# A change to a kernel

A Trainium2 kernel in Tile for eight cores. Each change is traced through the code before it is run; then its result is given, and at the end why.

## The inputs

From the reference program:

~~~python
kernel_name = 'mk_seq_postln_d1_jaxref_r8_ce12b5'
_drawn_inputs = setup_float32
def setup_float32(seed: int=0):
    np.random.seed(seed)
    _w = jnp.asarray
    def _L0_attn_setup():
        import jax, jax.numpy as jnp
        import numpy as np
        LN_EPS = 1e-05
        DENOM_EPS = 1e-06
        NUM_HEADS = 16
        def _layer_norm(x, gamma, beta):
            mu = jnp.mean(x, axis=-1, keepdims=True)
            var = jnp.mean(jnp.square(x - mu), axis=-1, keepdims=True)
            return (x - mu) * jax.lax.rsqrt(var + LN_EPS) * gamma + beta
        key = jax.random.key(0)
        k1, k2, k3 = jax.random.split(key, 3)
        B, L, D = (4, 512, 128)
        x = jax.random.normal(k1, (B, L, D), dtype=jnp.float32)
        gamma = jnp.ones((D,), dtype=jnp.float32)
        beta = jnp.zeros((D,), dtype=jnp.float32)
        Wqkv = jax.random.normal(k2, (D, 3 * D), dtype=jnp.float32) / np.sqrt(D)
        Wout = jax.random.normal(k3, (D, D), dtype=jnp.float32) / np.sqrt(D)
        return {'x': x, 'gamma': gamma, 'beta': beta, 'Wqkv': Wqkv, 'Wout': Wout}
    _L0_attn_in = _L0_attn_setup()
    def _L0_ffn_setup():
        import jax, jax.numpy as jnp
        import numpy as np
        B, S, D, E, F = (2, 256, 128, 14, 256)
        key = jax.random.key(0)
        k = jax.random.split(key, 4)
        h = jax.random.normal(k[0], (B, S, D), dtype=jnp.float32)
        router_w = jax.random.normal(k[1], (D, E), dtype=jnp.float32) * 0.02
        w1 = jax.random.uniform(k[2], (E, D, F), dtype=jnp.float32, minval=-1.0, maxval=1.0) * float(np.sqrt(6.0 / D))
        w2 = jax.random.uniform(k[3], (E, F, D), dtype=jnp.float32, minval=-1.0, maxval=1.0) * float(np.sqrt(6.0 / F))
        b1 = jnp.zeros((E, F), dtype=jnp.float32)
        b2 = jnp.zeros((E, D), dtype=jnp.float32)
        return {'h': h, 'router_w': router_w, 'w1': w1, 'b1': b1, 'w2': w2, 'b2': b2}
    _L0_ffn_in = _L0_ffn_setup()
    _d = {'L0_attn_x': _L0_attn_in['x'], 'L0_attn_gamma': _L0_attn_in['gamma'], 'L0_attn_beta': _L0_attn_in['beta'], 'L0_attn_Wqkv': _L0_attn_in['Wqkv'], 'L0_attn_Wout': _L0_attn_in['Wout'], 'L0_ffn_router_w': _L0_ffn_in['router_w'], 'L0_ffn_w1': _L0_ffn_in['w1'], 'L0_ffn_b1': _L0_ffn_in['b1'], 'L0_ffn_w2': _L0_ffn_in['w2'], 'L0_ffn_b2': _L0_ffn_in['b2']}
    _x0 = _d['L0_attn_x']
    _d['L0_attn_x'] = jax.random.normal(jax.random.fold_in(jax.random.key(0), 1), (2, 1024, 128), dtype=_x0.dtype)
    del _x0
    return _d
def setup_float32(seed=0):
    import zlib
    import numpy as np
    out = dict(_drawn_inputs(seed))
    spreads = {'L0_attn_gamma': (1.0, 0.6),
     'L0_attn_beta': (0.0, 0.1),
     'L0_ffn_b1': (0.0, 0.784),
     'L0_ffn_b2': (0.0, 0.769)}
    factors = {}
    for name, (base, spread) in spreads.items():
        noise = np.random.default_rng([zlib.crc32(name.encode()), seed]).standard_normal(out[name].shape)
        drawn = base * np.exp(spread * noise) if base else spread * noise
        out[name] = jnp.asarray(drawn.astype(out[name].dtype))
    for name, factor in factors.items():
        out[name] = (out[name] * factor).astype(out[name].dtype)
    return out
def setup_inputs():
    return {k: jnp.asarray(v).astype(jnp.bfloat16) for k, v in setup_float32(0).items()}
~~~

## The kernel

This version passes the check below.

~~~python
import numpy as np
from contextlib import ExitStack
from concourse import mybir, bass
from concourse.libnrt import logical_to_physical_core_id, get_dma_mask_from_physical, PhysicalAddress
ACT = mybir.ActivationFunctionType
ALU = mybir.AluOpType
X = mybir.AxisListType.X
bf = mybir.dt.bfloat16
f32 = mybir.dt.float32
E, F, D, H, HD = 14, 256, 128, 16, 8
L = D - 1
W = (11, 1, 1, 0, 0, 1, 0, 8, 2)
def input_shard_spec():
    return {"L0_attn_x": ("core_a", ("core_b", "hbm"), None)}
def kernel(tc, ins, outs):
    nc = tc.nc
    x = ins["L0_attn_x"][:, :, :]
    gamma = ins["L0_attn_gamma"][:]
    beta = ins["L0_attn_beta"][:]
    wqkv = ins["L0_attn_Wqkv"][:, :]
    wout = ins["L0_attn_Wout"][:, :]
    wr = ins["L0_ffn_router_w"][:, :]
    w1 = ins["L0_ffn_w1"][:, :, :]
    b1 = ins["L0_ffn_b1"][:, :]
    w2 = ins["L0_ffn_w2"][:, :, :]
    b2 = ins["L0_ffn_b2"][:, :]
    out = outs[0][:, :, :]
    stack = ExitStack()
    G = [list(range(8))]
    V, S, T, GP = nc.vector, nc.scalar, nc.tensor, nc.gpsimd
    with (
        tc.sbuf_pool(name="sb", bufs=1) as P,
        tc.sbuf_pool(name="hidp", bufs=12) as HP,
        tc.psum_pool(name="ps", bufs=1) as PS,
        tc.manual_schedule(),
    ):
        def sb(shape, dt, name):
            return P.tile(shape, dt, name=name)
        def bank(b, name, n=128, dt=f32):
            return PS.tile([128, n], dt, name=name, offset=2048 * b)
        xb = sb([128, 2, D], bf, "xb")
        wq_s = sb([128, 3 * D], bf, "wq_s")
        wg = sb([128, 3 * D], bf, "wg")
        gam = sb([128, 1], bf, "gam")
        bet = sb([128, 1], bf, "bet")
        wo_s = sb([128, D], bf, "wo_s")
        w1raw = sb([128, E, F], bf, "w1raw")
        w1p = sb([128, E, F], bf, "w1p")
        w2s = sb([128, E, 2, D], bf, "w2s")
        wr_s = sb([128, E], bf, "wr_s")
        b2_s = sb([128, D], bf, "b2_s")
        GP.memset(b2_s[:], 0.0)
        nc.sync.dma_start(out=xb[:, 0, :], in_=x[0, 0:128, :])
        nc.sync.dma_start(out=xb[:, 1, :], in_=x[0, 128:256, :])
        nc.sync.dma_start(out=wq_s[:], in_=wqkv)
        nc.sync.dma_start(out=gam[:], in_=gamma.unsqueeze(1), allow_slow_non_contiguous=True)
        nc.sync.dma_start(out=bet[:], in_=beta.unsqueeze(1), allow_slow_non_contiguous=True)
        S.preload_act_table_set("natural_log_exp_and_others")
        def load_w1(a, b):
            nc.sync.dma_start(out=w1raw[:, a:b, :], in_=w1[a:b].rearrange("e d f -> d e f"))
        load_w1(0, 4)
        load_w1(4, 8)
        nc.sync.dma_start(out=wo_s[:], in_=wout)
        nc.sync.dma_start(out=wr_s[:], in_=wr)
        load_w1(8, E)
        nc.sync.dma_start(out=w1p[L:D, :, :], in_=b1.unsqueeze(0))
        nc.sync.dma_start(out=b2_s[0:E, :], in_=b2)
        ident = sb([128, 128], bf, "ident")
        GP.memset(ident[:], 0.0)
        GP.affine_select(out=ident[:], in_=ident[:], compare_op=ALU.not_equal, fill=1.0, base=0,
                         pattern=[[-1, 128]], channel_multiplier=1)
        m16 = sb([128, H], f32, "m16")
        GP.memset(m16[:], 1.0)
        GP.affine_select(out=m16[:], in_=m16[:], compare_op=ALU.is_ge, fill=0.0, base=0,
                         pattern=[[-HD, H]], channel_multiplier=1)
        GP.affine_select(out=m16[:], in_=m16[:], compare_op=ALU.is_ge, fill=0.0, base=HD - 1,
                         pattern=[[HD, H]], channel_multiplier=-1)
        cm = sb([128, 128], bf, "cm")
        GP.affine_select(out=cm[:], in_=ident[:], compare_op=ALU.not_equal, fill=-1.0, base=-L,
                         pattern=[[0, 128]], channel_multiplier=1)
        GP.affine_select(out=cm[:], in_=cm[:], compare_op=ALU.not_equal, fill=0.0, base=-2 * L,
                         pattern=[[1, 128]], channel_multiplier=1)
        dmy = sb([128, 256], bf, "dmy")
        V.memset(dmy[:], 0.0)
        pd = bank(5, "pd", 256)
        def warm(n):
            for _ in range(n):
                T.matmul(pd[:], lhsT=dmy[:, 0:128], rhs=dmy[:], start=True, stop=True)
        ones = sb([1, 256], bf, "ones")
        V.memset(ones[:], 1.0)
        neg1 = sb([128, 1], f32, "neg1")
        V.memset(neg1[:], -1.0)
        epsln = sb([128, 1], f32, "epsln")
        V.memset(epsln[:], 1e-5)
        va = [sb([128, H, HD + 1], bf, f"va{j}") for j in range(2)]
        yT = [sb([128, 128], bf, f"yT{j}") for j in range(2)]
        for j in range(2):
            V.memset(va[j][:, :, HD:HD + 1], 1.0)
            V.memset(yT[j][96:128, :], 1.0)
        ident2 = sb([128, 128], bf, "ident2")
        V.tensor_scalar(out=ident2[:], in0=ident[:], scalar1=2.0, scalar2=None, op0=ALU.mult)
        vpid = V.partition_id()
        spid = nc.sync.partition_id()
        kva = sb([128, 8, 4, 9], bf, "kva")
        xstack = ExitStack()
        xch = xstack.enter_context(tc.collective(replica_groups=G, shared_outs=[kva[:]], sems=1))
        GP.tensor_tensor(out=wg[:], in0=wq_s[:], in1=gam[:].to_broadcast([128, 3 * D]), op=ALU.mult)
        epsd = sb([128, 128], bf, "epsd")
        GP.memset(epsd[:], 0.0)
        left = np.float32(1e-6)
        for r in range(3):
            part = np.float32(np.asarray([left]).view(np.uint32)[0:1].__and__(np.uint32(0xFFFF0000)).view(np.float32)[0])
            GP.memset(epsd[32 * r:32 * r + 1, :], float(part))
            left = np.float32(left - part)
        onesd = sb([128, 256], bf, "onesd")
        GP.memset(onesd[:], 1.0)
        pT = [bank(6 + j, f"pT{j}", 128, bf) for j in range(2)]
        pv = [bank(j, f"pv{j}") for j in range(2)]
        pk = [bank(2 + j, f"pk{j}") for j in range(2)]
        pq = bank(4, "pq", 256)
        T.matmul(pq[:], lhsT=ones[:, 0:128], rhs=ones[:], start=True, stop=False)
        warm(W[0])
        st1 = sb([128, 2, 6], f32, "st1")
        mv1 = sb([128, 2, 2], f32, "mv1")
        rs1 = sb([128, 2], f32, "rs1")
        xc = [sb([128, D], bf, f"xc{j}") for j in range(2)]
        for j in range(2):
            V.bn_stats(out=st1[:, j, :], in_=xb[:, j, :])
            V.bn_aggr(out=mv1[:, j, :], in_=st1[:, j, :])
            S.activation(out=rs1[:, j:j + 1], in_=mv1[:, j, 1:2], func=ACT.Ln, bias=epsln[:])
            S.activation(out=rs1[:, j:j + 1], in_=rs1[:, j:j + 1], func=ACT.Exp, scale=-0.5)
        for j in range(2):
            V.tensor_scalar(out=xc[j][:], in0=xb[:, j, :], scalar1=mv1[:, j, 0:1], scalar2=None, op0=ALU.subtract)
        zed = sb([128, 1024], bf, "zed")
        gat = [nc.dram_tensor(f"gat{j}", [8, 128, 128], bf) for j in range(2)]
        pio = sb([128, 1], f32, "pio")
        nmh = sb([128, 2], bf, "nmh")
        nml = sb([128, 2], bf, "nml")
        nmd = sb([128, 2], f32, "nmd")
        woc = sb([128, D], bf, "woc")
        stw = sb([128, 6], f32, "stw")
        mvw = sb([128, 2], f32, "mvw")
        xh = [sb([128, D], bf, f"xh{j}") for j in range(2)]
        xnT = [sb([128, 128], bf, f"xnT{j}") for j in range(2)]
        def beta_mm(j, kv):
            p, c = (pk, D) if kv == "k" else (pv, 2 * D)
            T.matmul(p[j][:], lhsT=bet[:].to_broadcast([128, 128]), rhs=wq_s[:, c:c + D], start=True, stop=False)
        for j in range(2):
            V.tensor_scalar(out=xh[j][:], in0=xc[j][:], scalar1=rs1[:, j:j + 1], scalar2=None, op0=ALU.mult)
            T.transpose(pT[j][:], xh[j][:], ident[:])
            if j == 0:
                beta_mm(0, "k")
                beta_mm(0, "v")
        beta_mm(1, "k")
        for j in range(2):
            V.tensor_copy(xnT[j][:], pT[j][:])
        for j in range(2):
            T.matmul(pk[j][:], lhsT=xnT[j][:], rhs=wg[:, D:2 * D], start=False, stop=True)
            T.matmul(pv[j][:], lhsT=xnT[j][:], rhs=wg[:, 2 * D:3 * D], start=False, stop=True)
            if j == 0:
                beta_mm(1, "v")
        T.matmul(pq[:], lhsT=wq_s[:, 0:D], rhs=bet[:].to_broadcast([128, 256]), start=False, stop=False)
        for j in range(2):
            T.matmul(pq[:, j * 128:(j + 1) * 128], lhsT=wg[:, 0:D], rhs=xnT[j][:], start=False, stop=(j == 1))
        pws = {}
        def center(h, b):
            pws[h] = bank(b, f"pw{h}", 512)
            T.matmul(pws[h][:], lhsT=cm[:], rhs=w1raw[:, 2 * h:2 * h + 2, :].rearrange("p e f -> p (e f)"), start=True, stop=True)
        def center_out(eng, h):
            o, i = w1p[0:L, 2 * h:2 * h + 2, :], pws[h][0:L, :].rearrange("p (e f) -> p e f", e=2)
            if eng is S:
                S.activation(out=o, in_=i, func=ACT.Copy)
            else:
                V.tensor_copy(o, i)
        ek = [sb([128, D], bf, f"ek{j}") for j in range(2)]
        ks = [sb([128, D], bf, f"ks{j}") for j in range(2)]
        def vh(j):
            return pv[j][:].rearrange("p (h e) -> p h e", h=H)
        rk = [sb([128, D], bf, f"rk{j}") for j in range(2)]
        for j in range(2):
            S.activation(out=ek[j][:], in_=pk[j][:], func=ACT.Exp)
            S.activation(out=va[j][:, :, 0:HD], in_=vh(j), func=ACT.Copy)
            V.tensor_scalar(out=rk[j][:], in0=pk[j][:], scalar1=0.0, scalar2=None, op0=ALU.max)
            V.tensor_scalar(out=ks[j][:], in0=ek[j][:], scalar1=1.0, scalar2=None, op0=ALU.min)
        center(0, 6)
        pkk = bank(2, "pkk", 36)
        parts = [(rk, 0), (ks, 0), (rk, 1), (ks, 1)]
        for i, (kk, j) in enumerate(parts):
            for g in range(4):
                T.matmul(pkk[32 * g:32 * g + 32, :], lhsT=kk[j][:, 32 * g:32 * g + 32], rhs=va[j][:, 4 * g:4 * g + 4, :],
                         start=(i == 0), stop=(i == 3))
        center(1, 7)
        center(2, 0)
        center(3, 1)
        kvc = sb([128, 36], bf, "kvc")
        V.bn_stats(out=stw[:], in_=wo_s[:])
        V.tensor_copy(kvc[:], pkk[:])
        inc = xch.remote_dma_broadcast_einops(kva[:].rearrange("p r a e -> p r (a e)"), kvc[:],
                                              remote_sem=xch.sems[0], repeat="R p f -> S p R f")
        xch.wait_inc(xch.sems[0], inc, acquire=[kva[:]])
        xstack.close()
        V.memset(w2s[0:1, :, 0, 0:1], 0.0)
        V.bn_aggr(out=mvw[:], in_=stw[:])
        nc.sync.dma_start(out=w2s[:, 0:7], in_=w2[0:7].rearrange("e (p c) d -> p e c d", c=2))
        GP.tensor_scalar(out=nmh[:], in0=mv1[:, :, 0], scalar1=-1.0, scalar2=None, op0=ALU.mult)
        GP.tensor_tensor(out=nmd[:], in0=mv1[:, :, 0], in1=nmh[:], op=ALU.add)
        GP.tensor_scalar(out=nml[:], in0=nmd[:], scalar1=-1.0, scalar2=None, op0=ALU.mult)
        GP.tensor_tensor(out=woc[:], in0=wo_s[:], in1=mvw[:, 0:1].to_broadcast([128, D]), op=ALU.subtract)
        GP.memset(zed[:], 0.0)
        GP.iota(pio[:], pattern=[[0, 1]], base=0, channel_multiplier=1, allow_small_or_imprecise_dtypes=True)
        iob = sb([128, E, 128], bf, "iob")
        GP.iota(iob[:], pattern=[[1, E], [0, 128]], base=0, channel_multiplier=0, allow_small_or_imprecise_dtypes=True)
        for j in range(2):
            nc.sync.dma_start(out=gat[j][:, :, :].flatten().rearrange("(p f) -> p f", p=128), in_=zed[:])
        nc.sync.dma_start(out=w2s[:, 7:14], in_=w2[7:14].rearrange("e (p c) d -> p e c d", c=2))
        eq = sb([128, 256], bf, "eq")
        qT = sb([128, 256], bf, "qT")
        S.activation(out=eq[:], in_=pq[:], func=ACT.Exp, bias=neg1[:])
        center_out(S, 0)
        V.scalar_tensor_tensor(out=qT[:], in0=eq[:], scalar=1.0, in1=pq[:], op0=ALU.min, op1=ALU.max)
        center_out(V, 1)
        center_out(S, 2)
        center_out(S, 3)
        pwr = bank(3, "pwr", E)
        T.matmul(pwr[:], lhsT=cm[:], rhs=wr_s[:], start=True, stop=True)
        center(4, 6)
        center_out(S, 4)
        pden = bank(4, "pden", 256)
        T.matmul(pden[:], lhsT=epsd[:], rhs=onesd[:], start=True, stop=False)
        center(5, 7)
        center(6, 2)
        wrh = sb([128, E], bf, "wrh")
        wrl = sb([128, E], bf, "wrl")
        kvs = sb([128, 4, 9], f32, "kvs")
        mine = kva[:, bass.ds((vpid // 4) * 4, 4)].rearrange("p r a e -> p a e r")
        ksbd = sb([128, 4, 4, HD], bf, "ksbd")
        kvbd = sb([128, 4, 4, HD], bf, "kvbd")
        m44 = m16[:].rearrange("p (g a) -> p g a", g=4).unsqueeze(3).to_broadcast([128, 4, 4, HD])
        V.tensor_reduce(out=kvs[:, :, HD:HD + 1], in_=mine[:, :, HD:HD + 1, :], axis=X, op=ALU.add)
        V.tensor_tensor(out=ksbd[:], in0=kvs[:, :, HD:HD + 1].unsqueeze(1).to_broadcast([128, 4, 4, HD]), in1=m44, op=ALU.mult)
        V.tensor_reduce(out=kvs[:, :, 0:HD], in_=mine[:, :, 0:HD, :], axis=X, op=ALU.add)
        V.tensor_copy(wrh[:], pwr[:])
        V.tensor_tensor(out=kvbd[:], in0=kvs[:, :, 0:HD].unsqueeze(1).to_broadcast([128, 4, 4, HD]), in1=m44, op=ALU.mult)
        T.matmul(pden[:], lhsT=ksbd[:].rearrange("p g a e -> p (g a e)"), rhs=qT[:], start=False, stop=True)
        pnum = bank(6, "pnum", 256)
        T.matmul(pnum[:], lhsT=kvbd[:].rearrange("p g a e -> p (g a e)"), rhs=qT[:], start=True, stop=True)
        pr = [bank(0, "pr0", D + 1), bank(1, "pr1", D + 2)]
        prx = [pr[j][:, 0:D] for j in range(2)]
        V.memset(pr[0][:, D:D + 1], (D * 1e-5) ** 0.5)
        for i in range(2):
            V.memset(pr[1][:, D + i:D + i + 1], (1 - 2 * i) * (D * 1e-5 / 2) ** 0.5)
        V.tensor_copy(w1p[0:L, 10, :], pws[5][0:L, 0:256])
        for j in range(2):
            T.matmul(prx[j], lhsT=ident2[:], rhs=xb[:, j, :], start=True, stop=False)
            for nm in (nmh, nml):
                T.matmul(prx[j], lhsT=ident2[:], rhs=nm[:, j:j + 1].to_broadcast([128, D]), start=False, stop=False)
        warm(W[6])
        lden = sb([128, 256], f32, "lden")
        rden = sb([128, 256], f32, "rden")
        attT = sb([128, 256], bf, "attT")
        cj = [slice(0, 128), slice(128, 256)]
        st2 = sb([128, 6], f32, "st2")
        mv2 = sb([128, 2], f32, "mv2")
        rs2 = sb([128, 2], f32, "rs2")
        for j in range(2):
            S.activation(out=lden[:, cj[j]], in_=pden[:, cj[j]], func=ACT.Ln)
        for j in range(2):
            S.activation(out=rden[:, cj[j]], in_=lden[:, cj[j]], func=ACT.Exp, scale=-1.0)
        for j in range(2):
            V.tensor_tensor(out=attT[:, cj[j]], in0=pnum[:, cj[j]], in1=rden[:, cj[j]], op=ALU.mult)
            T.matmul(prx[j], lhsT=attT[:, cj[j]], rhs=woc[:], start=False, stop=True)
        center_out(S, 6)
        V.tensor_copy(w1p[0:L, 11, :], pws[5][0:L, 256:512])
        warm(W[7])
        ya = [sb([128, D], bf, f"ya{j}") for j in range(2)]
        pU = [bank(2 + 2 * j, f"pU{j}", 128, bf) for j in range(2)]
        ssq = sb([128, 1], f32, "ssq")
        sqj = sb([128, D + 1], bf, "sqj")
        S.activation(out=sqj[:], in_=pr[0][:], func=ACT.Square, accum_out=ssq[:])
        S.activation(out=rs2[:, 0:1], in_=ssq[:], func=ACT.Ln, scale=1.0 / D)
        S.activation(out=rs2[:, 0:1], in_=rs2[:, 0:1], func=ACT.Exp, scale=-0.5)
        V.bn_stats(out=st2[:], in_=pr[1][:])
        V.tensor_tensor(out=wrl[:], in0=pwr[:], in1=wrh[:], op=ALU.subtract)
        V.bn_aggr(out=mv2[:], in_=st2[:])
        S.activation(out=rs2[:, 1:2], in_=mv2[:, 1:2], func=ACT.Ln, scale=(D + 2) / D)
        S.activation(out=rs2[:, 1:2], in_=rs2[:, 1:2], func=ACT.Exp, scale=-0.5)
        S.preload_act_table_set("gelu_and_others")
        def y_scale(j):
            V.tensor_tensor(out=ya[j][:], in0=prx[j], in1=rs2[:, j:j + 1].to_broadcast([128, 128]), op=ALU.mult)
        def y_transpose(j):
            T.transpose(pU[j][:], ya[j][:], ident[:])
        def y_out(j):
            V.tensor_copy(yT[j][0:L, :], pU[j][0:L, :])
        plog = [bank(3 + 2 * j, f"plog{j}", E) for j in range(2)]
        mx8 = sb([128, 2, 8], f32, "mx8")
        ix8 = sb([128, 2, 8], mybir.dt.uint32, "ix8")
        ixb = sb([128, 2], bf, "ixb")
        lg = sb([128, 2, E], f32, "lg")
        th = sb([128, 2, E], f32, "th")
        dn = sb([128, 2, E + 1], f32, "dn")
        V.memset(dn[:, :, E:E + 1], -1.0 / E)
        pp = sb([128, 2], f32, "pp")
        ixT = sb([128, 256], bf, "ixT")
        ohT = [sb([128, 128], bf, f"ohT{j}") for j in range(2)]
        mk = sb([128, E, 256], bf, "mk")
        GR = [(0, 0, 2), (0, 2, 4), (0, 6, 4), (0, 10, 4), (1, 0, 4), (1, 4, 4), (1, 8, 4), (1, 12, 2)]
        SLOT = [6, 0, 6, 4, 0, 6, 4, 2]
        POOL = (1, 3)
        HALVES = (1, 3, 5, 6)
        NG = len(GR)
        phs, hids = {}, {}
        def logits(j):
            T.matmul(plog[j][:], lhsT=yT[j][:], rhs=wrh[:], start=True, stop=False)
            T.matmul(plog[j][:], lhsT=yT[j][:], rhs=wrl[:], start=False, stop=True)
        def up(g, k0=0, k1=4):
            j, a, n = GR[g]
            ph = phs[g] if k0 else PS.tile([128, n, 2, 128], f32, name=f"ph{g}", offset=2048 * SLOT[g])
            for k in range(k0, min(n, k1)):
                for c in range(2):
                    T.matmul(ph[:, k, c, :], lhsT=w1p[:, a + k, c::2], rhs=yT[j][:],
                             start=(k % 2 == 0 and c == 0), stop=(k % 2 == 1 and c == 1))
            phs[g] = ph
        def max_idx(j):
            V.max_index(out=ix8[:, j, :], in_max=mx8[:, j, :], in_values=plog[j][:])
        def index_T(j):
            pix = bank(4 - j, f"pix{j}")
            T.matmul(pix[:], lhsT=ixb[:, j:j + 1].to_broadcast([128, 128]), rhs=ident[:], start=True, stop=True)
            return pix
        def gelu(g):
            j, a, n = GR[g]
            hid = HP.tile([128, 4, 2, 128], bf, name="hid", tag="hid")
            S.activation(out=hid[:, 0:n], in_=phs[g][:, 0:n], func=ACT.Gelu)
            hids[g] = hid
        def mask_tile(j, a, n):
            c = slice(128 * j, 128 * j + 128)
            V.tensor_tensor(out=mk[:, a:a + n, c], in0=ixT[:, c].unsqueeze(1).to_broadcast([128, n, 128]),
                            in1=iob[:, a:a + n, :], op=ALU.is_equal)
        def mask_both(a, b):
            for e in range(a, b):
                V.tensor_scalar(out=mk[:, e, :], in0=ixT[:], scalar1=float(e), scalar2=None, op0=ALU.is_equal)
        def mult(g, k0=0, k1=4):
            j, a, n = GR[g]
            n = min(n, k1)
            eng, step = GP if g in POOL else V, 2 if g in HALVES else n
            hm = []
            for k in range(k0, n, step):
                t = HP.tile([128, 4, 2, 128], bf, name="hm", tag="hm")
                eng.tensor_tensor(
                    out=t[:, 0:step], in0=hids[g][:, k:k + step],
                    in1=mk[:, a + k:a + k + step, 128 * j:128 * j + 128].unsqueeze(2).to_broadcast([128, step, 2, 128]), op=ALU.mult)
                hm += [t[:, i] for i in range(step)]
            return hm
        def down(g, hm, k0=0, k1=4):
            j, a, n = GR[g]
            for k in range(k0, min(n, k1)):
                for c in range(2):
                    T.matmul(po[j][:], lhsT=hm[k][:, c, :], rhs=w2s[:, a + k, c, :],
                             start=(g in (0, 4) and k == 0 and c == 0), stop=(g == 7 and k == 1 and c == 1))
        def onehot_T(j):
            GP.tensor_scalar(out=ohT[j][:], in0=ixT[:, 128 * j:128 * j + 128], scalar1=pio[:], scalar2=None, op0=ALU.is_equal)
        st3 = sb([128, 2, 6], f32, "st3")
        mv3 = sb([128, 2, 2], f32, "mv3")
        rs3 = sb([128, 2], f32, "rs3")
        ep3 = sb([128, 2], f32, "ep3")
        sd3 = sb([128, 2], f32, "sd3")
        res = [sb([128, D], bf, f"res{j}") for j in range(2)]
        yp = [sb([128, D], bf, f"yp{j}") for j in range(2)]
        def bias_mm(j):
            T.matmul(po[j][:], lhsT=ohT[j][:], rhs=b2_s[:], start=False, stop=False)
        def residual_mm(j):
            T.matmul(po[j][:], lhsT=ident[:], rhs=yp[j][:], start=False, stop=(j == 0))
        def final_scale(j):
            V.scalar_tensor_tensor(out=res[j][:], in0=po[j][:], scalar=mv3[:, j, 0:1],
                                   in1=rs3[:, j:j + 1].to_broadcast([128, 128]), op0=ALU.subtract, op1=ALU.mult)
        def gather(cc):
            for arm in tc.SwitchCoreId([mybir.EngineType.Pool], n=128):
                r = arm.logical % 8
                dst = logical_to_physical_core_id(arm.logical - r, arm.node_id_4)
                pa = PhysicalAddress.from_phys(dst, node_id=arm.node_id_4)
                if r != 0:
                    msk = get_dma_mask_from_physical(int(arm) % 128, dst)
                    for j in range(2):
                        cc.remote_dma(gat[j][r, :, :], res[j][:], remote_sem=cc.sems[j], pid=pa.pnc,
                                      routing_id=pa.rid, dma_engine_mask=msk)
                else:
                    tot = 0
                    for s in range(1, 8):
                        sp = logical_to_physical_core_id(arm.logical + s, arm.node_id_4)
                        tot += bin(get_dma_mask_from_physical(sp, dst)).count("1")
                    for j in range(2):
                        cc.wait_inc(cc.sems[j], tot, acquire=[gat[j][:, :, :]])
        cc = stack.enter_context(tc.collective(replica_groups=G, shared_outs=[gat[0][:, :, :], gat[1][:, :, :]], sems=2))
        cc.wait_entry_barrier(synchronizes=[gat[0][:, :, :], gat[1][:, :, :]])
        y_scale(0)
        y_transpose(0)
        warm(W[8])
        y_out(0)
        y_scale(1)
        logits(0)
        up(0, 0, 1)
        y_transpose(1)
        up(0, 1, 2)
        up(1, 0, 3)
        gelu(0)
        def max_val(j):
            V.max(out=mx8[:, j, :], in_=plog[j][:])
        def diff(j):
            V.tensor_tensor(out=lg[:, j, :], in0=plog[j][:], in1=mx8[:, j, 0:1].to_broadcast([128, E]), op=ALU.subtract)
        def index_col(j):
            V.tensor_copy(ixb[:, j:j + 1], ix8[:, j, 0:1])
        max_val(0)
        max_idx(0)
        y_out(1)
        logits(1)
        up(1, 3, 4)
        gelu(1)
        index_col(0)
        pix0 = index_T(0)
        up(7)
        max_val(1)
        diff(0)
        max_idx(1)
        V.tensor_copy(ixT[:, 0:128], pix0[:])
        index_col(1)
        diff(1)
        mask_tile(0, 2, 4)
        mask_tile(0, 0, 2)
        onehot_T(0)
        up(2)
        pix1 = index_T(1)
        V.tensor_copy(ixT[:, 128:256], pix1[:])
        up(3)
        gelu(2)
        S.activation(out=th[:], in_=lg[:], func=ACT.Tanh, scale=0.5)
        po = [bank(3, "po0")]
        hm0 = mult(0)
        hm1 = mult(1)
        up(4)
        down(0, hm0)
        mask_both(6, 10)
        gelu(3)
        up(5)
        V.tensor_scalar(out=dn[:, :, 0:E], in0=th[:], scalar1=-0.5, scalar2=0.5, op0=ALU.mult, op1=ALU.add)
        mask_both(10, 11)
        hm2 = mult(2)
        mask_both(11, 12)
        mask_tile(1, 0, 4)
        mask_both(12, E)
        hm3 = mult(3)
        mask_tile(1, 4, 2)
        gelu(4)
        down(1, hm1, 0, 2)
        down(2, hm2)
        up(6)
        gelu(5)
        down(1, hm1, 2, 4)
        po.append(bank(0, "po1"))
        V.reciprocal(out=dn[:], in_=dn[:])
        hm4 = mult(4)
        V.tensor_reduce(out=pp[:], in_=dn[:], axis=X, op=ALU.add)
        bias_mm(0)
        down(3, hm3, 0, 2)
        down(4, hm4)
        gelu(6)
        hm5 = mult(5)
        V.tensor_scalar(out=yp[0][:], in0=ya[0][:], scalar1=pp[:, 0:1], scalar2=None, op0=ALU.mult)
        gelu(7)
        S.preload_act_table_set("sqrt_and_others")
        hm6 = mult(6)
        hm7 = mult(7)
        onehot_T(1)
        GP.tensor_tensor(out=yp[1][:], in0=ya[1][:], in1=pp[:, 1:2].to_broadcast([128, 128]), op=ALU.mult)
        GP.tensor_tensor(out=ep3[:], in0=pp[:], in1=pp[:], op=ALU.mult)
        GP.tensor_scalar(out=ep3[:], in0=ep3[:], scalar1=1e-5, scalar2=None, op0=ALU.mult)
        down(5, hm5, 0, 2)
        down(3, hm3, 2, 4)
        down(5, hm5, 2, 4)
        residual_mm(0)
        down(6, hm6, 0, 2)
        bias_mm(1)
        residual_mm(1)
        down(6, hm6, 2, 4)
        down(7, hm7)
        def std3(j):
            V.bn_aggr(out=mv3[:, j, :], in_=st3[:, j, :])
            S.activation(out=sd3[:, j:j + 1], in_=mv3[:, j, 1:2], func=ACT.Sqrt, bias=ep3[:, j:j + 1])
        def rstd3(j):
            V.reciprocal(out=rs3[:, j:j + 1], in_=sd3[:, j:j + 1])
        V.bn_stats(out=st3[:, 0, :], in_=po[0][:])
        std3(0)
        V.bn_stats(out=st3[:, 1, :], in_=po[1][:])
        rstd3(0)
        std3(1)
        final_scale(0)
        rstd3(1)
        final_scale(1)
        gather(cc)
        ov = out.rearrange("b (s j q) d -> j (b s) (q d)", s=4, j=2)
        with tc.If(spid == 0):
            for j in range(2):
                nc.sync.dma_start(out=out[0, j * 128:(j + 1) * 128, :], in_=res[j][:])
            for j in range(2):
                nc.sync.dma_start(out=ov[j, 1:8], in_=gat[j][1:8, :, :].rearrange("r q d -> r (q d)"))
        stack.close()
~~~

## The check

Each version is built for the chip and then run in the instruction-level simulator with its race detector on. The run must end, and the outputs must be finite and agree with the reference within bounds. A version can fail by a data race, a semaphore race, a deadlock, NaN or inf, wrong values, a read of memory that it has not written, or a refusal by the build. The simulator fills memory that was never written with NaN and refuses most reads of bytes that still belong to an earlier tile. Tile gives a tile its slot at its first write; tiles of one tag take their slots in the order in which the code first writes them, while other ready work may be reordered; a deadlock over slots is found when the kernel is built.

## Change 1, to the kernel above

~~~diff
--- before.py
+++ after.py
@@ -179,8 +179,11 @@
         rk = [sb([128, D], bf, f"rk{j}") for j in range(2)]
         for j in range(2):
             S.activation(out=ek[j][:], in_=pk[j][:], func=ACT.Exp)
+            if j == 0:
+                V.tensor_scalar(out=rk[j][:], in0=pk[j][:], scalar1=0.0, scalar2=None, op0=ALU.max)
+            else:
+                S.activation(out=rk[j][:], in_=pk[j][:], func=ACT.Relu)
             S.activation(out=va[j][:, :, 0:HD], in_=vh(j), func=ACT.Copy)
-            V.tensor_scalar(out=rk[j][:], in0=pk[j][:], scalar1=0.0, scalar2=None, op0=ALU.max)
             V.tensor_scalar(out=ks[j][:], in0=ek[j][:], scalar1=1.0, scalar2=None, op0=ALU.min)
         center(0, 6)
         pkk = bank(2, "pkk", 36)
@@ -193,14 +196,12 @@
         center(2, 0)
         center(3, 1)
         kvc = sb([128, 36], bf, "kvc")
-        V.bn_stats(out=stw[:], in_=wo_s[:])
         V.tensor_copy(kvc[:], pkk[:])
         inc = xch.remote_dma_broadcast_einops(kva[:].rearrange("p r a e -> p r (a e)"), kvc[:],
                                               remote_sem=xch.sems[0], repeat="R p f -> S p R f")
         xch.wait_inc(xch.sems[0], inc, acquire=[kva[:]])
         xstack.close()
         V.memset(w2s[0:1, :, 0, 0:1], 0.0)
-        V.bn_aggr(out=mvw[:], in_=stw[:])
         nc.sync.dma_start(out=w2s[:, 0:7], in_=w2[0:7].rearrange("e (p c) d -> p e c d", c=2))
         GP.tensor_scalar(out=nmh[:], in0=mv1[:, :, 0], scalar1=-1.0, scalar2=None, op0=ALU.mult)
         GP.tensor_tensor(out=nmd[:], in0=mv1[:, :, 0], in1=nmh[:], op=ALU.add)
@@ -218,7 +219,9 @@
         S.activation(out=eq[:], in_=pq[:], func=ACT.Exp, bias=neg1[:])
         center_out(S, 0)
         V.scalar_tensor_tensor(out=qT[:], in0=eq[:], scalar=1.0, in1=pq[:], op0=ALU.min, op1=ALU.max)
+        V.bn_stats(out=stw[:], in_=wo_s[:])
         center_out(V, 1)
+        V.bn_aggr(out=mvw[:], in_=stw[:])
         center_out(S, 2)
         center_out(S, 3)
         pwr = bank(3, "pwr", E)
~~~

### Trace

1. The hunks in order.
 - Hunk 1 is in the feature loop over `j`. For j=0, `rk[0]` stays a Vector max with 0, now placed before the `va[0]` copy. For j=1, `rk[1]` becomes a Scalar `Relu` from `pk[1]` (bank 3).
 - Hunk 2 removes `V.bn_stats(out=stw[:], in_=wo_s[:])` before the `kvc` copy, and `V.bn_aggr(out=mvw[:], in_=stw[:])` after `xstack.close()`.
 - Hunk 3 puts `bn_stats` after the `qT` instruction and `bn_aggr` after `center_out(V, 1)`. The buffers are `stw` [128,6] f32 and `mvw` [128,2] f32. No semaphore, tag or shape changes.

2. Hunk 1, legality. `rk[1]` is a [128,128] bf16 SBUF tile and `pk[1]` is fp32 PSUM. Scalar may read PSUM and write SBUF, so both operands are allowed. The Trainium skill's ScalarE page says relu is filler in every table set, so `natural_log_exp_and_others` serves it without a switch. Relu equals max with 0. The value is the same up to the engine's path.

3. Hunk 1, order. Trip j=0 on Scalar: Exp of `pk[0]` (bank 2), then the `va[0]` copy from `pv[0]` (bank 0). On Vector: `rk[0]` from bank 2, then `ks[0]` from SBUF `ek[0]`. Trip j=1 on Scalar: Exp, then Relu, both on bank 3, then the `va[1]` copy from bank 1. On Vector only `ks[1]` remains.
 - Could Exp on Scalar and max on Vector meet in bank 2? It is one tensor accessed by two engines, and Tile serializes such a same-bank pair within a tensor.
 - Bank 3 now has Scalar alone at that point, so that pair is gone.
 - The matmuls of `parts` read `rk[1]` as `lhsT`, traced after the loop, so its dependency on the Scalar write is recorded.
 - `pkk` reuses bank 2 after the readers of `pk[0]`; both those reads are traced before it. `pwr` later takes bank 3 after the Relu in trace order.

4. Hunk 2, `stw`. Its only reader is `bn_aggr`. After the change `bn_stats` still precedes `bn_aggr` in the Vector stream, with `center_out(V, 1)` between them. `wo_s` was loaded by DMA far above. The writer comes before the reader, so this part closes.

5. Hunk 2, `mvw`. Which lines read it? Only `GP.tensor_tensor(out=woc[:], in0=wo_s[:], in1=mvw[:, 0:1].to_broadcast([128, D]), op=ALU.subtract)`. Where does this stand relative to the new writer? In the changed text the order is:
 - `xstack.close()`, the `w2s` memset, the `w2s[:, 0:7]` DMA;
 - the `nmh`, `nmd`, `nml` instructions on GP, then `woc`;
 - `zed` memset, two iotas, the `gat` fills, the second `w2s` DMA;
 - `eq`, `center_out(S, 0)`, `qT`, `bn_stats`, `center_out(V, 1)`, `bn_aggr`.
 The read of `mvw` is therefore traced before its only write.

6. Can another line fill `mvw` earlier? It is allocated by `mvw = sb([128, 2], f32, "mvw")` with no memset, and no DMA names it. The first and only writer is the moved `bn_aggr`.

7. Could scheduling repair the order? Dependencies come from the access history in trace order: the `woc` read has no earlier write to wait for, and the later `bn_aggr` gets a write-after-read edge on it. That edge makes the write wait for the read. The block also runs under `tc.manual_schedule()`. So Vector cannot fill `mvw` first, on any schedule.

8. Consequence. At the read, `mvw` has no written contents; since a tile gets its slot at its first write, it may not even have a slot. If carried through, 128 partitions of column 0 would be NaN, `woc` would be NaN, and `prx` and the output with it. The read itself is the earlier event.

9. Remaining placement. On Vector, the new `bn_stats` stands between `qT` and `center_out(V, 1)`, with SBUF operands only. The removed pair carried no other wait: `kvc` waits for `pkk` through its own dependency, and the `w2s` memset still orders before its DMA.

10. Weighing. Hunk 1 looks sound: the new Scalar read of bank 3 is alone there, and its consumer is traced later. The move of `bn_aggr` below the `woc` line leaves `mvw` read before any write, certain on every schedule. The forecast is failure by a read of memory never written; NaN in the output would be its downstream form.

Verdict before the run: it reads memory that it has not written, or goes out of bounds (chance of passing: 3 in 100).

### Result

The version read memory that it had not written, or went out of bounds.

~~~text
concourse.bass_interp.WorkerFailure: Worker process crashed during simulation: 5 (exit code 1), 7 (exit code 1)
Worker 5 raised RuntimeError: Attempt to read data for sbuf tensor mvw_220 (id: 44) accessed memory that's uninitialized
(The other workers' errors are in this exception's `raised`, and on stderr.)
~~~

## Trying a fix

Step 5 found this fault: the tensor `mvw_220` that workers 5 and 7 could not read is `mvw`, read by the `woc` subtraction before the moved `bn_aggr`. The repair needs that read traced after the write, so the `woc` line follows `bn_aggr` and the Vector placement stays.

~~~diff
--- before.py
+++ after.py
@@ -207,5 +207,4 @@
         GP.tensor_tensor(out=nmd[:], in0=mv1[:, :, 0], in1=nmh[:], op=ALU.add)
         GP.tensor_scalar(out=nml[:], in0=nmd[:], scalar1=-1.0, scalar2=None, op0=ALU.mult)
-        GP.tensor_tensor(out=woc[:], in0=wo_s[:], in1=mvw[:, 0:1].to_broadcast([128, D]), op=ALU.subtract)
         GP.memset(zed[:], 0.0)
         GP.iota(pio[:], pattern=[[0, 1]], base=0, channel_multiplier=1, allow_small_or_imprecise_dtypes=True)
@@ -223,4 +222,5 @@
         center_out(V, 1)
         V.bn_aggr(out=mvw[:], in_=stw[:])
+        GP.tensor_tensor(out=woc[:], in0=wo_s[:], in1=mvw[:, 0:1].to_broadcast([128, D]), op=ALU.subtract)
         center_out(S, 2)
         center_out(S, 3)
~~~

`woc` now has `bn_aggr` before it in trace order, so its read waits for a real write, and its only readers, the `attT` matmuls, are traced later. The GP queue waits there for Vector, but `bn_stats`, `center_out(V, 1)` and `bn_aggr` need nothing from later GP work, so no cycle forms. The Relu path never reached comparison of outputs in the failed run; it is the small remaining risk. Chance of passing: 94 in 100.

The patched version passed the check.

The run confirms that tracing `woc` below `bn_aggr` suffices; the patched version was not run on a chip. The patch cures the fault and keeps every hunk, but gives up `woc` ahead of the `zed` memset and the iotas, and Pool may wait there for Vector. Any later place above the `attT` matmuls would also serve. "that workers 5 and 7 could not read" guesses at worker 7: only worker 5's error is printed. The Relu was not tested alone.

## Why change 1 failed

The deciding rule, from the code and the runs: dependencies follow the order in which the code traces accesses, so a tile's write must be traced above its read. Before the change, `bn_aggr` stood just after the `w2s` memset, above the Pool block, and that alone protected the subtraction.

On a chip. By the code, nothing fills `mvw` before `woc` is computed, so `woc` takes whatever bytes were there and the attention output is centred by a wrong value (not run).

The trace in hindsight. The forecast was right, and steps 5 to 7 decided it. Step 8 left open whether the tile would have a slot at the read; the message is a simulator error about uninitialized memory, so the failure came in simulation and not in the build. The first result does not test hunk 1, but the patched version keeps the Scalar `Relu` and passed with it.

To carry over. When the write of a tile is moved later in a Tile kernel, look for every reader, on the same engine or another, and check that each reader that needs that write still stands below it in the code, because a read traced above the write does not wait for it.
